# A change to a kernel

A Trainium2 kernel in raw Bass. Each change is traced through the code before it is run; then its result is given, and at the end why.

## The inputs

From the reference program:

~~~python
kernel_name = 'mk_seq_postln_d1_jaxref_r4_7acbf6'
~~~

The reference program's inputs, by name, type and shape:

~~~text
L0_attn_x: float32 [8, 1024, 256]
L0_attn_norm_w: float32 [256]
L0_attn_W_in: float32 [1024, 256]
L0_attn_conv_w: float32 [512, 1, 4]
L0_attn_conv_b: float32 [512]
L0_attn_W_dt: float32 [512, 512]
L0_attn_b_dt: float32 [512]
L0_attn_W_B: float32 [16, 512]
L0_attn_W_C: float32 [16, 512]
L0_attn_A_log: float32 [512, 16]
L0_attn_D_param: float32 [512]
L0_attn_W_out: float32 [256, 512]
L0_attn_residual_scale: float32 []
L0_ffn_w_router: float32 [256, 8]
L0_ffn_w1: float32 [8, 256, 1024]
L0_ffn_b1: float32 [8, 1024]
L0_ffn_w2: float32 [8, 1024, 256]
L0_ffn_b2: float32 [8, 256]
~~~

## The kernel

This version passes the check below. Parts that the changes do not touch are left out, as marked.

~~~python
import numpy as np
import concourse.bass as bass
from concourse import mybir
from contextlib import ExitStack
F32 = mybir.dt.float32
I32 = mybir.dt.int32
U32 = mybir.dt.uint32
ALU = mybir.AluOpType
ACT = mybir.ActivationFunctionType
AX = mybir.AxisListType
B, L, DM, DI, NS = 8, 1024, 256, 512, 16
E, HF, CAP = 8, 1024, 768
T = 20
NB = 52
LP = NB * T
NC = 2 * NB
NQ = 2 * NC
CH = 704
def ok(j):
    return 0 <= j < NB
def ssm_phase(nc, d, YA, X2d, LGd, Bd, Cd):
    ctx = ExitStack()
    with ctx:
        def sb(name, shape, dt=F32):
            return ctx.enter_context(nc.sbuf_tensor(name, shape, dt))
        def sem(name):
            return ctx.enter_context(nc.semaphore(name))
        DA = sb("DA", [128, 4, 8, 4, 16, 11])
        H = sb("H", [128, 3, 4, CH])
        BB = sb("BB", [128, 2, 16, 4, 10])
        CB = sb("CB", [128, 2, 16, 4, 10])
        WIN = sb("WIN", [128, 2, 1024])
        WDT = sb("WDT", [128, 4, 512])
        WBC = sb("WBC", [128, 4, 64])
        WO = sb("WO", [128, 4, 256])
        WR = sb("WR", [128, 2, 8])
        ID = sb("ID", [128, 128])
        MEAN = sb("MEAN", [128, 128])
        CD = sb("CD", [128, 4, 4, 128])
        SM = sb("SM", [128, 96])
        AS = SM[:, 0:64].rearrange("p (a n) -> p a n", a=4)
        CW = SM[:, 64:80].rearrange("p (a k) -> p a k", a=4)
        PV = SM[:, 80:92].rearrange("p (k a) -> p k a", k=3)
        NW = SM[:, 92:94]
        SC = SM[:, 94:96]
        CST = sb("CST", [128, 4])
        XT = sb("XT", [128, 2, 2, 160])
        XN = sb("XN", [128, 2, 2, 160])
        RST = sb("RST", [128, 160])
        XB = sb("XB", [128, 4, 8, 23])
        TA = sb("TA", [128, 4, 8, 20])
        TB = sb("TB", [128, 4, 8, 20])
        XC = sb("XC", [128, 2, 4, 8, 20])
        DX = sb("DX", [128, 2, 4, 8, 21])
        DT = sb("DT", [128, 2, 4, 8, 20])
        SG = sb("SG", [128, 2, 4, 8, 21])
        Z = sb("Z", [128, 4, 8, 20])
        BS = sb("BS", [16, 2, 8, 10])
        CS = sb("CS", [64, 4, 8, 10])
        XR = sb("XR", [80, 2, 256])
        VV = sb("VV", [80, 2, 256])
        BN = sb("BN", [80, 2, 6])
        MVR = sb("MVR", [80, 2, 2])
        NM = sb("NME", [80, 2])
        SD = sb("SD", [80, 2])
        X2T = sb("X2T", [128, 4, 80])
        LGS = sb("LGS", [80, 2, 8])
        SQ = sb("SQ", [128, 4, 64])
        SN = sb("SN", [128, 2, 4])
        HALF = sb("HALF", [128, 4])
        FC = sb("FC", [128, 2, 4])
        CAR = sb("CAR", [128, 4, 64])
        PM = ctx.enter_context(nc.psum_tensor("PM", [128, 2048], F32))
        PAZ = ctx.enter_context(nc.psum_tensor("PAZ", [128, 1024], F32))
        PA, PZ = PAZ[:, 0:512], PAZ[:, 512:1024]
        BOTH = PAZ[:].rearrange("p (m n) -> p m n", m=2)[:, :, 0:320]
        YB = [ctx.enter_context(nc.psum_tensor(f"YB{i}", [128, 512], F32)) for i in range(2)]
# ... lines 78 to 95 left out
            sem("xc"), sem("u"), sem("sg"), sem("m1"), sem("ca"), sem("scan"), sem("red"))
        s_z, s_v, s_bn, s_mv, s_lgs = sem("z"), sem("v"), sem("bn"), sem("mv"), sem("lgs")
        KD = 0.5 / (0.0495 + 1e-8)
        PRE_C, PRE_CV, PRE_W, N_PRE = 9, 27, 29, 34
# ... lines 100 to 106 left out
        W_ALL = 16 * len(loads)
        def U(c):
            return PM[:, 320 * (c % 2):320 * (c % 2) + 320].rearrange("p (a b t) -> p a b t", a=4, b=8)
        def DBX(u):
            return PM[:, 640 + CH * (u % 2):640 + CH * (u % 2) + CH]
        def YP(q):
            return YB[q % 2][:, 0:160]
        def NP(q):
            return YB[1 - q % 2][:, 256:384]
        def two(j):
            return 32 * (j // 2 + 1)
        def one(j):
            return 16 * (j // 2 + 1)
# ... lines 120 to 137 left out
        def wait_free(eng, users, i, k):
            for n in range(1, 3 * len(users)):
                w, m = i + (k - n) // len(users), (k - n) % len(users)
                ahead, done, value = users[m]
                if ok(w + ahead):
                    eng.wait_ge(done, value(w + ahead))
                    return
        def parts(j):
            lo, hi = max(T * j - 10, 0), min(T * j + 10, L)
            cut = min(hi, (lo // 128 + 1) * 128)
            return [(l, h, l - (T * j - 10)) for l, h in ((lo, cut), (cut, hi)) if h > l]
        def lg_done(j):
            return 16 * 8 * sum(len(parts(k)) for k in range(j))
        def lg_out(eng, j):
            eng.wait_ge(s_lgs, j + 1)
            for g in range(2):
                for b in range(4):
                    for l, h, r in parts(j):
                        eng.dma_start(LGd[l % 128:l % 128 + h - l, 8 * (4 * g + b) + l // 128, :],
                                      LGS[20 * b + r:20 * b + r + h - l, g, :]).then_inc(s_lgd, 16)
# ... lines 158 to 224 left out
        def scalar_program(eng):
# ... lines 226 to 233 left out
            DUE = [0, 3, 3, 10, 12, 18, 19, 27, 35, 41, 43, 50, 56, 56, 58, 64, 64]
            def exp_a(j, n):
                v = DA[:, (2 * j + n // 2) % 4, 4 * (n % 2):4 * (n % 2) + 4].rearrange(
                    "p b a n t -> p (b a n) t")[:, :, 1:11]
                eng.activation(v, v, ACT.Exp, scale=16.0).then_inc(s_da, 1)
# ... lines 239 to 246 left out
                            "p u (a t) -> p u a t", t=11)[:, :, :, 10], ACT.Square).then_inc(s_hsq, 1)
                    if s == 0 and ok(i + 3):
                        j = i + 3
                        eng.wait_ge(s_xt[j % 2], one(j))
                        if ok(i):
                            eng.wait_ge(s_sg, i + 1)
                        elif ok(i + 1):
                            eng.wait_ge(s_xc, i + 2)
                        eng.activation(TB[:, 0:2].rearrange("p a b t -> p a (b t)"), XT[:, j % 2],
                                       ACT.Square).then_inc(s_sq, 1)
                    if s == 1 and ok(i + 3):
                        j = i + 3
                        eng.wait_ge(s_ssum, j + 1)
                        if ok(i + 2):
                            eng.wait_ge(s_br, 2 * j - 1)
                        if j > 0:
                            eng.wait_ge(s_xn, j)
                        eng.activation(RST[:], PA[:, 320:480], ACT.Copy).then_inc(s_ms, 1)
                    if s == 1 and ok(i + 2):
                        j = i + 2
                        eng.wait_ge(s_br, 2 * j + 2)
                        if j > 0:
                            eng.wait_ge(s_halo, j)
                        eng.activation(XB[:, :, :, 3:23].rearrange("p (m a) b t -> p m (a b) t", m=2),
                                       BOTH.rearrange("p m (n t) -> p m n t", t=20), ACT.Copy).then_inc(s_xb, 1)
                    if s == 5 and ok(i + 2):
                        j = i + 2
                        eng.wait_ge(s_cv, 2 * (j + 1))
                        if ok(i + 3):
                            eng.wait_ge(s_ssum, j + 2)
                        eng.activation(TB[:].rearrange("p (m a) b t -> p m (a b t)", m=2), BOTH, ACT.Tanh).then_inc(s_th, 1)
                    if s in (1, 3, 5) and ok(i):
                        exp_a(i, (s + 1) // 2)
                    if s == 9 and ok(i + 2):
                        j = i + 2
                        if j > 0:
                            eng.wait_ge(s_dt, j)
                        for n, (p, m) in enumerate(((PA, 1), (PZ, 0))):
                            eng.wait_ge(s_dtp, 2 * j + n + 1)
                            for a in range(2):
                                eng.activation(TA[:, 2 * m + a].rearrange("p b t -> p (b t)"),
                                               p[:, 160 * a:160 * a + 160], ACT.Exp,
                                               bias=PV[:, 1, 2 * m + a:2 * m + a + 1]).then_inc(s_ex, 1)
                        pv = PZ[:, 320:480].rearrange("p (b c t) -> p c b t", b=8, c=2)
                        q0 = (2 * j) % 4
                        if j >= 1:
                            eng.wait_ge(s_bd[(j - 1) % 2], two(j - 1))
                        eng.activation(BS[:], pv[0:16], ACT.Copy).then_inc(s_bcs, 1)
                        if j >= 2:
                            eng.wait_ge(s_cd[j % 2], two(j - 2))
                        eng.activation(CS[32:48, q0:q0 + 2, :, 1:10], pv[32:48, :, :, 0:9],
                                       ACT.Copy).then_inc(s_bcs, 1)
                        eng.activation(CS[32:48, q0 + 1, :, 0:1], pv[32:48, 0, :, 9:10],
                                       ACT.Copy).then_inc(s_bcs, 1)
                        if j >= 1:
                            eng.wait_ge(s_cd[(j - 1) % 2], two(j - 1))
                        eng.activation(CS[32:48, (q0 + 2) % 4, :, 0:1], pv[32:48, 1, :, 9:10],
                                       ACT.Copy).then_inc(s_bcs, 1)
                    if s == 11 and ok(i - 2):
                        j = i - 2
                        eng.wait_ge(s_tr, j + 1)
                        if j > 0:
                            eng.wait_ge(s_lg, j)
                        eng.activation(X2T[:].rearrange("p a b -> p (a b)"), PA[:, 0:320],
                                       ACT.Copy).then_inc(s_x2t, 1)
                    if s == 12:
                        if ok(i + 2):
                            j = i + 2
                            eng.wait_ge(s_min, j + 1)
                            eng.activation(TA[:], TA[:], ACT.Ln, bias=CST[:, 3:4]).then_inc(s_ln, 1)
                        if ok(i + 3):
                            j = i + 3
                            eng.wait_ge(s_ms, j + 1)
                            eng.activation(RST[:], RST[:], ACT.Ln, bias=CST[:, 0:1]).then_inc(s_root, 1)
                        if ok(i + 2):
                            j = i + 2
                            eng.wait_ge(s_ln, j + 1)
                            eng.activation(TA[:], TA[:], ACT.Tanh, bias=CST[:, 2:3], scale=KD).then_inc(s_dth, 1)
                        if ok(i + 3):
                            j = i + 3
                            eng.wait_ge(s_root, j + 1)
                            eng.activation(RST[:], RST[:], ACT.Exp, scale=-0.5).then_inc(s_rs, 1)
                    if s == 14 and ok(i + 1):
                        j = i + 1
                        eng.wait_ge(s_gt, 2 * (j + 1))
                        if ok(i + 2):
                            eng.wait_ge(s_xc, j + 2)
                        eng.activation(TB[:].rearrange("p (m a) b t -> p m (a b t)", m=2), BOTH, ACT.Tanh,
                                       scale=0.5).then_inc(s_tg, 1)
                    if ok(i + 1):
                        j = i + 1
                        c0 = (2 * j) % 4
                        for n in range(DUE[s], DUE[s + 1]):
                            a, m = n // 16, n % 16
                            if n == 0:
                                eng.wait_ge(s_dt, j + 1)
                                if j == 0:
                                    eng.wait_ge(s_pre, N_PRE)
                                if j >= 2:
                                    eng.wait_ge(s_scan, 16 * (j - 1))
                            eng.activation(
                                DA[:, c0:c0 + 2, :, a, m, 1:11].rearrange("p c b t -> p b c t"),
                                DT[:, j % 2, a].rearrange("p b (c t) -> p b c t", c=2), ACT.Tanh,
                                scale=AS[:, a, m:m + 1]).then_inc(s_z64, 1)
                    if s == 15 and ok(i + 1):
                        eng.wait_ge(s_z64, 64 * (i + 2))
                        exp_a(i + 1, 0)
            lg_out(eng, NB - 1)
            eng.wait_ge(s_lgd, lg_done(NB))
        def vector_program(eng):
            eng.memset(MEAN[:], 1.0 / 256).then_inc(s_pre, 1)
            eng.memset(HALF[:], -0.5).then_inc(s_pre, 1)
            for col, val in enumerate((1e-6, 1e-5, -0.0505 * KD, 1.0)):
                eng.memset(CST[:, col:col + 1], val).then_inc(s_pre, 1)
            eng.memset(CS[:], 0.0).then_inc(s_pre, 1)
            eng.memset(XB[:, :, :, 0:3], 0.0).then_inc(s_pre, 1)
            eng.memset(SG[:, 0, :, :, 0:1], 0.0).then_inc(s_pre, 1)
            eng.wait_ge(s_small, 32)
            eng.tensor_scalar(CW, CW, 0.5, None, ALU.mult).then_inc(s_pre, 1)
            eng.tensor_scalar(PV[:, 0, :], PV[:, 0, :], 0.5, None, ALU.mult).then_inc(s_pre, 1)
            eng.wait_ge(s_pre, 11)
            for k in range(4):
                for a in range(4):
                    eng.tensor_scalar(CD[:, k, a], ID[:], CW[:, a, k:k + 1], None, ALU.mult).then_inc(s_pre, 1)
            eng.wait_ge(s_wload, W_ALL)
            for k in range(2):
                eng.tensor_scalar(WIN[:, k], WIN[:, k], NW[:, k:k + 1], None, ALU.mult).then_inc(s_pre, 1)
            eng.memset(DX[:, 0, :, :, 0:1], 0.0).then_inc(s_pre, 1)
            eng.memset(DA[:, :, :, :, :, 0:1].rearrange("p c b a n t -> p (c b a n) t"), 0.0).then_inc(s_pre, 1)
            eng.wait_ge(s_prea, 2)
            eng.tensor_scalar(AS, AS, -0.5 / (8.0 + 1e-8), None, ALU.mult).then_inc(s_pre, 1)
            eng.wait_ge(s_prea, 3)
            eng.tensor_scalar(SC[:, 0:1], SC[:, 1:2], 0.125, 0.125, ALU.mult, ALU.add).then_inc(s_pre, 1)
            eng.wait_ge(s_pre, N_PRE - 1)
            eng.tensor_scalar(WO[:], WO[:], SC[:, 0:1], None, ALU.mult).then_inc(s_pre, 1)
            def vw(t):
                return t.rearrange("p a b t -> p b a t")
            def dt_x(c):
                j, t = c // 2, slice(10 * (c % 2), 10 * (c % 2) + 10)
                eng.wait_ge(s_dt, j + 1)
                eng.wait_ge(s_xc, j + 1)
                if c >= 2:
                    eng.wait_ge(s_m1, 8 * (c - 1))
                eng.tensor_tensor(U(c), DT[:, j % 2, :, :, t], XC[:, j % 2, :, :, t], ALU.mult).then_inc(s_u, 1)
                if c == 0:
                    eng.wait_ge(s_u, 1)
                    eng.memset(U(0).rearrange("p a b t -> p (a b) t")[:, :, 0:9], 0.0).then_inc(s_u, 1)
            def mult(q, u):
                c, g = q // 2, q % 2
                if u == 0:
                    eng.wait_ge(s_bb[q % 2], one(q))
                    eng.wait_ge(s_u, c + 2)
                if 4 * q + u >= 2:
                    eng.wait_ge(s_scan, 4 * q + u - 1)
                eng.tensor_tensor(
                    DBX(u).rearrange("p (a n t) -> p a n t", a=4, n=16)[:, :, :, 1:11],
                    U(c)[:, :, 4 * g + u, :].unsqueeze(2).to_broadcast([128, 4, 16, 10]),
                    BB[:, q % 2, :, u, :].unsqueeze(1).to_broadcast([128, 4, 16, 10]), ALU.mult).then_inc(s_m1, 1)
            def carry(q, u):
                o = PM[:, 640:640 + 2 * CH].rearrange("p (a t) -> p a t", t=11)[:, :, 0]
                if 4 * q + u >= 2:
                    eng.wait_ge(s_scan, 4 * q + u)
                if q < 2:
                    eng.memset(o, 0.0).then_inc(s_ca, 1)
                else:
                    if u == 0:
                        eng.wait_ge(s_car, q - 1)
                    eng.tensor_copy(o, CAR[:, u:u + 2].rearrange("p u a -> p (u a)")).then_inc(s_ca, 1)
            def scan(q, u):
                eng.wait_ge(s_m1, 4 * q + u + 1)
                eng.wait_ge(s_ca, 2 * q + u // 2 + 1)
                if u == 0:
                    eng.wait_ge(s_da, q + 1)
                    if q >= 3:
                        eng.wait_ge(s_ys, 3 * (q - 2))
                a0 = DA[:, (q // 2) % 4, 4 * (q % 2) + u].rearrange("p a n t -> p (a n t)")
                eng.tensor_tensor_scan(H[:, q % 3, u], a0, DBX(u), 0.0, ALU.mult, ALU.add).then_inc(s_scan, 1)
            def norm_sum(q):
                eng.wait_ge(s_nrm, q + 1)
                if q >= 2:
                    eng.wait_ge(s_pow, q - 1)
                eng.tensor_reduce(SN[:, q % 2], NP(q).rearrange("p (u a) -> p u a", u=4), AX.X,
                                  ALU.add).then_inc(s_red, 1)
            def z_out(q):
                c, g = q // 2, q % 2
                j, cc = c // 2, c % 2
                o = vw(Z[:, :, 4 * g:4 * g + 4, 10 * cc:10 * cc + 10])
                yv = YP(q).rearrange("p (u a t) -> p u a t", u=4, a=4)
                eng.wait_ge(s_ys, 3 * (q + 1))
                if q % 4 == 0 and j > 0:
                    eng.wait_ge(s_op, j)
                    eng.wait_ge(s_sgh, j)
                eng.wait_ge(s_sg, j + 1)
                eng.tensor_tensor(o, yv, vw(SG[:, j % 2, :, 4 * g:4 * g + 4, 10 * cc:10 * cc + 10]),
                                  ALU.mult).then_inc(s_z, 1)
            for i in range(-4, NB + 3):
                live = ok(i)
                for s in range(16):
                    r, u = s // 4, s % 4
                    q = 4 * i + r
                    if live and s == 0:
                        dt_x(2 * i)
                    if live and s == 4:
                        dt_x(2 * i + 1)
                    if s == 6 and ok(i + 2):
                        j = i + 2
                        eng.wait_ge(s_th, j + 1)
                        if j >= 2:
                            eng.wait_ge(s_dtp, 2 * (j - 1))
                            eng.wait_ge(s_dx, j - 1)
                        eng.scalar_tensor_tensor(
                            XC[:, j % 2].rearrange("p (m a) b t -> p m (a b t)", m=2),
                            TB[:].rearrange("p (m a) b t -> p m (a b t)", m=2), 1.0, BOTH,
                            ALU.add, ALU.mult).then_inc(s_xc, 1)
                    if live and u % 2 == 0:
                        mult(q, u)
                        carry(q, u)
                        mult(q, u + 1)
                    if u == 2 and 1 <= q <= NQ - 2:
                        norm_sum(q - 1)
                    if live:
                        scan(q, u)
                    if u == 0 and 0 <= q - 3 < NQ:
                        z_out(q - 3)
                    if s == 13 and ok(i - 1):
                        j = i - 1
                        eng.wait_ge(s_op, j + 1)
                        eng.wait_ge(s_xr, 128 * (j + 1))
                        if j > 0:
                            eng.wait_ge(s_x2d, 128 * j)
                            eng.wait_ge(s_ya, 128 * j)
                            eng.wait_ge(s_tr, j)
                        eng.scalar_tensor_tensor(
                            VV[:].rearrange("p a b -> p (a b)"), XR[:].rearrange("p a b -> p (a b)"), 2.0,
                            PZ[0:80, :], ALU.mult, ALU.add).then_inc(s_v, 1)
                        eng.wait_ge(s_v, j + 1)
                        for g in range(2):
                            eng.bn_stats(BN[:, g], VV[:, g]).then_inc(s_bn, 1)
                        eng.wait_ge(s_bn, 2 * (j + 1))
                        if j > 0:
                            eng.wait_ge(s_sd, j)
                        for g in range(2):
                            eng.bn_aggr(MVR[:, g], BN[:, g]).then_inc(s_mv, 1)
                    if s == 15 and ok(i + 1):
                        j = i + 1
                        eng.wait_ge(s_tg, j + 1)
                        if j >= 2:
                            eng.wait_ge(s_z, 4 * (j - 1))
                        eng.scalar_tensor_tensor(
                            SG[:, j % 2, :, :, 1:21].rearrange("p (m a) b t -> p m (a b) t", m=2),
                            TB[:].rearrange("p (m a) b t -> p m (a b) t", m=2), 1.0,
                            BOTH.rearrange("p m (n t) -> p m n t", t=20), ALU.add, ALU.mult).then_inc(s_sg, 1)
                    if s == 15 and ok(i - 2):
                        j = i - 2
                        eng.wait_ge(s_lg, j + 1)
                        if j > 0:
                            eng.wait_ge(s_lgd, lg_done(j))
                        eng.tensor_copy(LGS[:].rearrange("p a b -> p (a b)"), PA[0:80, 320:336]).then_inc(s_lgs, 1)
        def gpsimd_program(eng):
            eng.wait_ge(s_pre, PRE_CV)
            for i in range(-4, NB + 3):
                live = ok(i)
                for s in range(16):
                    r, u = s // 4, s % 4
                    q = 4 * i + r
                    if s == 5 and ok(i + 1):
                        j = i + 1
                        if j >= 2:
                            eng.wait_ge(s_ys, 12 * (j - 2) + 10)
                        eng.wait_ge(s_xc, j + 1)
                        eng.tensor_tensor(DX[:, j % 2, :, :, 1:21], XC[:, j % 2],
                                          PV[:, 2, :].unsqueeze(2).unsqueeze(3).to_broadcast([128, 4, 8, 20]),
                                          ALU.mult).then_inc(s_dx, 1)
                        if j > 0:
                            eng.tensor_copy(DX[:, j % 2, :, :, 0:1], DX[:, 1 - j % 2, :, :, 20:21]).then_inc(s_dxh, 1)
                    if s == 8 and ok(i + 2) and ok(i + 3):
                        j = i + 2
                        eng.wait_ge(s_cv, 2 * (j + 1))
                        eng.tensor_copy(XB[:, :, :, 0:3], XB[:, :, :, 20:23]).then_inc(s_halo, 1)
                    if s == 14 and ok(i - 1):
                        j = i - 1
                        eng.wait_ge(s_mv, 2 * (j + 1))
                        eng.tensor_scalar(NM[:], MVR[:, :, 0], -1.0, 0.0, ALU.mult, ALU.add).then_inc(s_ve, 1)
                        eng.tensor_scalar(SD[:], MVR[:, :, 1], 1.0, 1e-5, ALU.mult, ALU.add).then_inc(s_ve, 1)
                        eng.wait_ge(s_ve, 2 * (j + 1))
                        eng.tensor_tensor(SD[:], SD[:], HALF[0:80, 0:2], ALU.pow).then_inc(s_sd, 1)
                        eng.wait_ge(s_sd, j + 1)
                        for g in range(2):
                            eng.tensor_scalar(VV[:, g], VV[:, g], NM[:, g:g + 1], SD[:, g:g + 1],
                                              ALU.add, ALU.mult).then_inc(s_x2, 1)
                    if s == 10 and ok(i + 2):
                        j = i + 2
                        eng.wait_ge(s_ex, 4 * (j + 1))
                        eng.tensor_scalar(TA[:], TA[:], 1e13, 0.0, ALU.min, ALU.max).then_inc(s_min, 1)
                    if s == 14 and ok(i + 2):
                        j = i + 2
                        eng.wait_ge(s_dth, j + 1)
                        if j >= 2:
                            eng.wait_ge(s_z64, 64 * (j - 1))
                            eng.wait_ge(s_u, 2 * j - 1)
                        eng.tensor_scalar(DT[:, j % 2], TA[:], 0.0495 / 0.5, 0.0505, ALU.mult, ALU.add).then_inc(s_dt, 1)
                    if s == 1 and ok(i) and i > 0:
                        j = i
                        eng.wait_ge(s_sg, j)
                        if j >= 2:
                            eng.wait_ge(s_z, 4 * (j - 1))
                        eng.tensor_copy(SG[:, j % 2, :, :, 0:1], SG[:, 1 - j % 2, :, :, 20:21]).then_inc(s_sgh, 1)
                    if u == 2 and 1 <= q <= NQ - 2:
                        p = q - 1
                        eng.wait_ge(s_red, p + 1)
                        eng.tensor_tensor(FC[:, p % 2], SN[:, p % 2], HALF[:], ALU.pow).then_inc(s_pow, 1)
                        eng.wait_ge(s_pow, p + 1)
                        eng.tensor_scalar(FC[:, p % 2], FC[:, p % 2], 1.25, 1.0, ALU.mult, ALU.min).then_inc(s_fac, 1)
                        eng.wait_ge(s_fac, p + 1)
                        eng.wait_ge(s_ca, 2 * (p + 2))
                        eng.tensor_tensor(CAR[:], H[:, p % 3].rearrange("p u (a t) -> p u a t", t=11)[:, :, :, 10],
                                          FC[:, p % 2].unsqueeze(2).to_broadcast([128, 4, 64]),
                                          ALU.mult).then_inc(s_car, 1)
                    if s == 14 and ok(i + 3):
                        j = i + 3
                        eng.wait_ge(s_rs, j + 1)
                        if j >= 2:
                            eng.wait_ge(s_gt, 2 * (j - 1))
                        eng.tensor_tensor(XN[:, j % 2], XT[:, j % 2], RST[:].unsqueeze(1).to_broadcast([128, 2, 160]),
                                          ALU.mult).then_inc(s_xn, 1)
                    if live:
                        h = H[:, q % 3, u].rearrange("p (a n t) -> p a n t", a=4, n=16)[:, :, :, 0:10]
                        cb = CB[:, q % 2, :, u, :].unsqueeze(1).to_broadcast([128, 4, 16, 10])
                        if u == 0:
                            eng.wait_ge(s_cb[q % 2], one(q))
                        eng.wait_ge(s_scan, 4 * q + u + 1)
                        eng.tensor_tensor(h, h, cb, ALU.mult).then_inc(s_hc, 1)
        def tensor_program(eng):
            def y_sum(q, n0, n1):
                if not 0 <= q < NQ:
                    return
                hv = H[:, q % 3].rearrange("p u (a n t) -> p u a n t", a=4, n=16)
                yv = YP(q).rearrange("p (u a t) -> p u a t", u=4, a=4)
                if n0 == 0:
                    c, g = q // 2, q % 2
                    j, cc = c // 2, c % 2
                    eng.wait_ge(s_dx, j + 1)
                    if j > 0:
                        eng.wait_ge(s_dxh, j)
                    if q >= 2:
                        eng.wait_ge(s_z, q - 1)
                    if 1 <= q < NQ:
                        eng.wait_ge(s_red, min(q, NQ - 2))
                    eng.matmul(yv, ID[:], DX[:, j % 2, :, 4 * g:4 * g + 4, 10 * cc:10 * cc + 10].rearrange(
                        "p a b t -> p b a t"), start=True, stop=False)
                    eng.wait_ge(s_hc, 4 * (q + 1))
                for n in range(n0, n1):
                    mm = eng.matmul(yv, ID[:], hv[:, :, :, n, 0:10], start=False, stop=n == 15)
                mm.then_inc(s_ys, 1)
            def project(j, c0, p):
                for a in range(2):
                    for k in range(2):
                        mm = eng.matmul(p[:, 160 * a:160 * a + 160], WIN[:, k, c0 + 128 * a:c0 + 128 * a + 128],
                                        XN[:, j % 2, k], start=k == 0, stop=k == 1)
                return mm
            def conv(j, m, p):
                eng.matmul(p[:, 0:320].rearrange("p (a n) -> p a n", a=2), ID[:],
                           PV[:, 0, 2 * m:2 * m + 2].unsqueeze(2).to_broadcast([128, 2, 160]), start=True, stop=False)
                for a in range(2):
                    for k in range(4):
                        mm = eng.matmul(p[:, 160 * a:160 * a + 160].rearrange("p (b t) -> p b t", b=8),
                                        CD[:, k, 2 * m + a], XB[:, 2 * m + a, :, k:k + 20],
                                        start=False, stop=a == 1 and k == 3)
                return mm
            def dt_proj(j, m, p):
                for a in range(2):
                    c = 256 * m + 128 * a
                    for k in range(4):
                        mm = eng.matmul(p[:, 160 * a:160 * a + 160], WDT[:, k, c:c + 128],
                                        XC[:, j % 2, k].rearrange("p b t -> p (b t)"), start=k == 0, stop=k == 3)
                return mm
            eng.wait_ge(s_pre, PRE_C)
            for i in range(-4, NB + 3):
                if i == 0:
                    eng.wait_ge(s_pre, N_PRE)
                for s in range(16):
                    r, u = s // 4, s % 4
                    q = 4 * i + r
                    if u == 0:
                        y_sum(q - 2, 11, 16)
                    if u == 0 and 1 <= q <= NQ - 2:
                        p = q - 1
                        eng.wait_ge(s_hsq, q)
                        for a in range(2):
                            mm = eng.matmul(NP(p), MEAN[:], SQ[:, :, 32 * a:32 * a + 32], start=a == 0, stop=a == 1)
                        mm.then_inc(s_nrm, 1)
                    if u == 2:
                        y_sum(q - 1, 0, 6)
                    if u == 3:
                        y_sum(q - 1, 6, 11)
                    if s == 0 and ok(i + 3):
                        j = i + 3
                        eng.wait_ge(s_sq, j + 1)
                        wait_free(eng, users_pa, i, MS)
                        for a in range(2):
                            mm = eng.matmul(PA[:, 320:480], MEAN[:], TB[:, a].rearrange("p b t -> p (b t)"),
                                            start=a == 0, stop=a == 1)
                        mm.then_inc(s_ssum, 1)
                    if s == 0 and ok(i + 2):
                        j = i + 2
                        eng.wait_ge(s_xn, j + 1)
                        if j == 0:
                            eng.wait_ge(s_pre, PRE_W)
                        if not ok(i + 3):
                            wait_free(eng, users_pa, i, BR0)
                        project(j, 0, PA).then_inc(s_br, 1)
                        wait_free(eng, users_pz, i, BR1)
                        project(j, 256, PZ).then_inc(s_br, 1)
                    if s == 2 and ok(i + 2):
                        j = i + 2
                        eng.wait_ge(s_xb, j + 1)
                        conv(j, 1, PZ).then_inc(s_cv, 1)
                    if s == 3 and ok(i + 2):
                        j = i + 2
                        wait_free(eng, users_pa, i, CV0)
                        conv(j, 0, PA).then_inc(s_cv, 1)
# ... lines 668 to 717 left out
            def _(eng):
                sync_program(eng)
            @block.scalar
            def _(eng):
                scalar_program(eng)
            @block.vector
            def _(eng):
                vector_program(eng)
            @block.gpsimd
            def _(eng):
                gpsimd_program(eng)
            @block.tensor
            def _(eng):
                tensor_program(eng)
def moe_phase(nc, d, YA, X2d, LGd, out):
    ctx = ExitStack()
    with ctx:
        def sb(name, shape, dt=F32):
            return ctx.enter_context(nc.sbuf_tensor(name, shape, dt))
        def sem(name):
            return ctx.enter_context(nc.semaphore("m_" + name))
# ... lines 739 to 742 left out
        XR = sb("XRE", [128, 2, 6, 256])
        XT = sb("XTE", [128, 2, 2, 768])
        HT = sb("HT", [128, 8, 768])
        YS = sb("YS", [128, 3, 2, 256])
        LO = sb("LO", [128, 2, 2, 8, 128])
        HI = sb("HI", [128, 2, 64, 96])
        GT = sb("GT", [128, 2, 48])
        MC = sb("MC", [128, 456])
        ID, TRI, IOL, TK, IO = MC[:, 0:128], MC[:, 128:256], MC[:, 256:384], MC[:, 384:448], MC[:, 448:456]
        ONE = sb("ONE2", [128, 128])
        LG = sb("LG", [128, 64, 8])
        P = sb("P", [128, 64, 8])
        VL = sb("VL", [128, 2, 64, 8])
        OH = sb("OH", [128, 2, 64, 8])
        MM = sb("MM", [128, 8, 64])
        MK = sb("MK", [128, 8, 64])
        CI = sb("CI", [128, 8, 64])
        POS = sb("POS", [128, 64, 8])
        R = sb("R", [128, 3, 64])
        PK, EK, BK, DR, SL, LW, GA = [sb(n, [128, 2, 64]) for n in ("PK", "EK", "BK", "DR", "SL", "LW", "GA")]
        IX = sb("IX", [128, 3, 2, 64], I32)
        IG = sb("IG", [128, 2, 48], I32)
        BN = sb("BN2", [128, 4, 8, 6])
        MV = sb("MV2", [128, 4, 8, 2])
        SD = sb("SD2", [128, 8, 8])
        NM = sb("NM", [128, 8, 8])
        HALF = sb("HALF2", [128, 8])
        PB = [ctx.enter_context(nc.psum_tensor(f"PE{i}", [128, 512], F32)) for i in range(8)]
# ... lines 771 to 782 left out
        RT_P, RT_MM, RT_G, RT_IX = 6, 21, 37, 42
        XRW = X2d
        XF = HI[:].rearrange("p a b c -> p (a b c)").rearrange("p (k j n) -> p k j n", k=6, j=8)
        YF = HT[:].rearrange("p a b -> p (a b)").rearrange("p (k j n) -> p k j n", k=3, j=8)
        YB = YA.rearrange("(b r) n -> b r n", b=B)
        GP = PB[1][:, 0:96]
        IOP = PB[7][:, 0:128]
        def rows(b):
            return XF[:, b] if b < 6 else YF[:, b - 6]
        def bank(n):
            return PB[(2 + n) % 8]
        def evacuated(n):
            if n < 3:
                return s_xtc, n + 1
            e, k = (n - 3) // 22, (n - 3) % 22
            if k < 16:
                return (s_hr, s_hv)[k % 2], 8 * e + k // 2 + 1
            if k < 19:
                return s_xtc, 3 * (e + 1) + k - 15
            return s_ys, 3 * e + k - 18
        def hidden(e, m, h):
            return 3 + 22 * e + 2 * m + h
        def turned(e, c):
            return c if e == 0 else 22 * e - 3 + c
        def result(e, c):
            return 22 * (e + 1) + c
        def shares(b):
            return (6, 7) if b < B - 1 else (4, 6)
# ... lines 811 to 833 left out
            def load_w(e):
                if e >= E:
                    return
                if e >= 2:
                    eng.wait_ge(s_h, 16 * (e - 1))
                eng.dma_start(W1[:, e % 2], d["w1"][e].rearrange("(a p) n -> p a n", p=128)).then_inc(s_wl[e % 2], 16)
                if e >= 2:
                    eng.wait_ge(s_y, 3 * (e - 1))
                eng.dma_start(W2[:, e % 2], d["w2"][e].rearrange("(a p) n -> p a n", p=128)).then_inc(s_wl[e % 2], 16)
# ... lines 843 to 872 left out
            def bc(t):
                return t.unsqueeze(2).to_broadcast([128, 64, 8])
# ... lines 875 to 967 left out
            def turn(e):
                if e >= E:
                    return
                if e >= 2:
                    eng.wait_ge(s_h, 16 * (e - 1))
                for c in range(3):
                    eng.wait_ge(s_xt, 3 * e + c + 1)
                    eng.tensor_copy(XT[:, e % 2, :, 256 * c:256 * c + 256],
                                    bank(turned(e, c))[:].rearrange("p (a n) -> p a n", a=2)).then_inc(s_xtc, 1)
# ... lines 977 to 992 left out
            def normed(b):
                eng.wait_ge(s_nm, b + 1)
                for j in range(shares(b)[1], 8):
                    eng.tensor_scalar(rows(b)[:, j], rows(b)[:, j], SD[:, b, j:j + 1], NM[:, b, j:j + 1],
                                      ALU.mult, ALU.add).then_inc(s_x3v, 1)
# ... lines 998 to 1022 left out
            def load_e(e):
                if e >= E:
                    return
                if e >= 2:
                    eng.wait_ge(s_xt, 3 * (e - 1))
                for c in range(6):
                    eng.indirect_dma_start(
                        out=XR[:, e % 2, c], out_offset=None, in_=XRW,
                        in_offset=bass.IndirectOffsetOnAxis(ap=IG[:, 0, 6 * e + c:6 * e + c + 1].bitcast(U32), axis=0),
                        bounds_check=B * LP - 1, oob_is_err=False).then_inc(s_xe[e % 2][c // 2], 16)
# ... lines 1033 to 1120 left out
            def _(eng):
                sync_program(eng)
            @block.scalar
            def _(eng):
                scalar_program(eng)
            @block.vector
            def _(eng):
                vector_program(eng)
            @block.gpsimd
            def _(eng):
                gpsimd_program(eng)
            @block.tensor
            def _(eng):
                tensor_program(eng)
def build(nc, d, out):
    YA = nc.dram_tensor("YA", [B * LP, DM], F32, kind="Internal").ap()
    X2d = nc.dram_tensor("X2d", [B * LP, DM], F32, kind="Internal").ap()
    LGd = nc.dram_tensor("LGd", [128, 8 * B, E], F32, kind="Internal").ap()
    Bd = nc.dram_tensor("Bd", [NC, 2, NS, 40], F32, kind="Internal").ap()
    Cd = nc.dram_tensor("Cd", [NC, 2, NS, 40], F32, kind="Internal").ap()
    ssm_phase(nc, d, YA, X2d, LGd, Bd, Cd)
    moe_phase(nc, d, YA, X2d, LGd, out)
def kernel(**inputs):
# ... lines 1144 to 1174 left out
    for n, v in arrays.items():
        v = np.ascontiguousarray(v)
        feed[f"in_{n}"] = v
        d[n] = nc.dram_tensor(f"in_{n}", v.shape, mybir.dt.from_np(v.dtype), kind="ExternalInput").ap()
    out = nc.dram_tensor("out_y", [B * L, DM], F32, kind="ExternalOutput").ap()
# ... lines 1180 to 1183 left out
~~~

## The check

Each version is built for the chip and then run in the instruction-level simulator with its race detector on. The run must end, and the outputs must be finite and agree with the reference within bounds. A version can fail by a data race, a semaphore race, a deadlock, NaN or inf, wrong values, a read of memory that it has not written, or a refusal by the build. The simulator fills memory that was never written with NaN and refuses most reads of bytes that still belong to an earlier tile.

## Change 1, to the kernel above

~~~diff
--- before.py
+++ after.py
@@ -444,10 +444,6 @@
                 for s in range(16):
                     r, u = s // 4, s % 4
                     q = 4 * i + r
-                    if live and s == 0:
-                        dt_x(2 * i)
-                    if live and s == 4:
-                        dt_x(2 * i + 1)
                     if s == 6 and ok(i + 2):
                         j = i + 2
                         eng.wait_ge(s_th, j + 1)
@@ -464,6 +460,10 @@
                         mult(q, u + 1)
                     if u == 2 and 1 <= q <= NQ - 2:
                         norm_sum(q - 1)
+                    if s == 2 and live:
+                        dt_x(2 * i + 1)
+                    if s == 6 and ok(i + 1):
+                        dt_x(2 * i + 2)
                     if live:
                         scan(q, u)
                     if u == 0 and 0 <= q - 3 < NQ:
~~~

### Trace

1. Hunk 1 removes, from the head of the vector slot loop, `dt_x(2 * i)` at s 0 and `dt_x(2 * i + 1)` at s 4. Hunk 2 adds, after `norm_sum` and before `scan`, `dt_x(2 * i + 1)` at s 2 when live and `dt_x(2 * i + 2)` at s 6 when `ok(i + 1)`. Touched: U (PSUM PM columns 0 to 639), DT, XC, and semaphores s_dt, s_xc, s_m1, s_u.

2. Coverage of c. At i = -1, s 6, `ok(0)` holds and dt_x(0) runs. At i = 0, s 2 gives c = 1 and s 6 gives c = 2. At i = 25 these give 51 and 52. At i = 51, s 2 gives 103, and s 6 is skipped because ok(52) is false. Thus 0 to 103 each run once, in ascending order.

3. Does s_u keep its meaning? dt_x(0) takes it to 1 and its memset to 2; dt_x(c) then leaves c + 2. `mult` waits `s_u, c + 2`. For q = 0 at i = 0, s 0, the value 2 comes from i = -1. For q = 2 (c = 1) at s 8, the value 3 comes from s 2. For q = 4 at i = 1, s 0, the value 4 comes from i = 0, s 6. Every producer precedes its wait on the vector queue, and the wait demands completion.

4. Can an early dt_x overwrite a U still being multiplied? c = 2i + 2 uses the even half, last read by c = 2i, in q = 4i and 4i + 1. At s 6, q = 4i + 1 and u = 2, so both remaining `mult` calls are already issued above the new line. The wait is `s_m1, 8 * (c - 1)` = 16i + 8. The count after mult(4i + 1, 3) is 4(4i + 2) = 16i + 8, so the wait is reachable and covers the final reader. Placing the call before those mults would have hung; here it sits after them.

5. The odd half: c = 2i + 1 at s 2 waits for 16i. After q = 4i - 1 the count is 16i, and by s 2 four more are issued. That covers all readers of c = 2i - 1. At i = 0, c = 1 has no earlier user.

6. Are DT and XC ready sooner? dt_x(2i + 2) has j = i + 1 and waits s_dt and s_xc for i + 2. GpSimd makes that DT at iteration i - 1, s 14; vector makes that XC at i - 1, s 6. For i = -1 these are iteration -2 slots. GpSimd there waits s_dth from scalar s 12 of the same trip, and scalar waits s_min from GpSimd s 10. None of them needs vector work beyond the current point.

7. Does DT production wait on a moved dt_x? GpSimd waits `s_u, 2 * j - 1` at s 14. With j = i + 1 in trip i - 1 that is 2i + 1, reached by dt_x(2i - 1), now at trip i - 1, s 2. In trip 0, j = 2 asks for 3, reached by dt_x(1) at s 2. No cycle forms. The same wait protects DT[j % 2]: its previous contents belong to j - 2, whose last reader is dt_x(2j - 3), leaving exactly 2j - 1.

8. XC reuse. At s 6, XC[i % 2] is rewritten for j = i + 2. Its readers dt_x(2i) and dt_x(2i + 1) are now at i - 1, s 6 and i, s 2, both earlier on the same queue. The intervening mult at s 8 cannot order them, but `mult(4i, 0)` at s 0 waits on dt_x(2i). For dt_x(2i + 1), `carry` for q = 4i + 1 at s 4 waits for 16i + 4 scans, among them the s 2 scan issued after dt_x(2i + 1), so the old read precedes the later write. The new dt_x(2i + 2) reads the other slot, XC[(i + 1) % 2], and waits for its write.

9. PSUM. U spans banks 0 and 1; DBX and carry share bank 1. The printed users of PM are all on vector, so no new two-engine meeting appears. The opening memset of U(0) follows its own `s_u` wait. Operands and shapes are unchanged.

10. Some scalar, tensor and GpSimd lines are left out, as are the `wait_free` user lists; nothing is assumed of them. Does an s_xc or s_sg producer now stall? XC is written before the new s 6 call, and SG at s 15 still follows waits already met.

11. The riskiest access is dt_x(2i + 2) overwriting the even U half; `eng.wait_ge(s_m1, 8 * (c - 1))` closes it with exactly the mults issued. The forecast is a pass.

Verdict before the run: it passes the check (chance of passing: 90 in 100).

### Result

The version passed the check. It also gave the right result on a Trainium2 chip.

## Why change 1 passed

A near version failed with a data race:

~~~text
RaceCondition: Single-core race (core 0)
READ(XC) without proper synchronization with prior op WRITE(XC) which is DVE instruction #55, but this READ is only synchronized with DVE instructions through #54.
Prior Instruction I-10233 : DVE TensorScalarPtr wait:S[dx]>=1 out=[dt.float32@XC_set:[[1280, 128], [1, 640]]] in=[dt.float32@TB_set:[[640, 128], [1, 640]], 1, dt.float32@PAZ_set:[[1024, 128], [512, 2], [1, 320]]] op0=AluOpType.add reverse0=False op1=AluOpType.mult reverse1=False apply_transpose=False is_tensor_scalar_addr=False is_scalar_tensor_tensor=True is_tensor_tensor_scan=False negate_second_output=False  update:S[xc]++1
[cut]
~~~

From that version to this one:

~~~diff
--- before.py
+++ after.py
@@ -461,7 +461,7 @@
                     if u == 2 and 1 <= q <= NQ - 2:
                         norm_sum(q - 1)
-                    if s == 6 and live:
+                    if s == 2 and live:
                         dt_x(2 * i + 1)
-                    if s == 10 and ok(i + 1):
+                    if s == 6 and ok(i + 1):
                         dt_x(2 * i + 2)
                     if live:
~~~

The tightest point is XC's two slots. At s 6 of trip i the vector engine rewrites slot `j % 2` with `j = i + 2`, the slot that held step i. `dt_x(2 * i + 1)` reads `XC[:, j % 2]` for step i, so it must be issued before that write. The line `if s == 2 and live:` does this. The other moved call, `dt_x(2 * i + 2)` at s 6, reads the other slot.

In the near version `dt_x(2 * i + 1)` stood at s 6, after the XC write in the same slot iteration. The message's write I-10233 waits `S[dx]>=1`. By `eng.wait_ge(s_dx, j - 1)` that is j = 2, issued in trip 0 into slot 0. The unsynchronized read is likely `dt_x(1)`, whose `eng.wait_ge(s_xc, j + 1)` asks only for 1, while the write raises s_xc to 3. It would also read step 2's data in place of step 0's (not run). The message shows that same-engine order alone does not make the read safe, which agrees with the Trainium skill on read-after-write. Before the change, s 4 also preceded s 6.

U reuse holds because the s 6 call follows both remaining `mult` calls, so `8 * (c - 1)` = 16i + 8 is reached.

The trace in hindsight. Step 8 decided it, by placing both readers of the rewritten slot before the s 6 write; step 4 settled the U overwrite. This statement in step 8 is false: "The intervening mult at s 8 cannot order them". s 8 comes after both the s 2 read and the s 6 write. What intervenes is s 4, where `carry` for q = 4i + 1 waits for 16i + 4 scans, among them the s 2 and s 3 scans issued after `dt_x(2 * i + 1)`. The counts in steps 2 to 7 recompute correctly. Step 10 set the left-out lines aside without a guess; the pass settles that doubt, and the chip run gave the right result.

To carry over. When a read of a two-slot buffer is moved along an engine's queue, check that it stays ahead of the write that refills its slot, since a wait counting only the older write does not cover the newer one.
